# A change to a kernel

A Trainium2 kernel in raw Bass. Each change is traced through the code before it is run; then its result is given, and at the end why.

## The inputs

From the reference program:

~~~python
kernel_name = 'mk_adj_resnorm_d4_adj_r2_b1cbf4'
~~~

The reference program's inputs, by name, type and shape:

~~~text
x: float32 [8, 1024, 128]
adj: float32 [1024, 1024]
L0_gnn_W: float32 [128, 128]
L0_gnn_b_lin: float32 [128]
L0_gnn_b: float32 [128]
L1_gnn_W1: float32 [256, 128]
L1_gnn_b1: float32 [256]
L1_gnn_g1: float32 [256]
L1_gnn_be1: float32 [256]
L1_gnn_W2: float32 [128, 256]
L1_gnn_b2: float32 [128]
L1_gnn_g2: float32 [128]
L1_gnn_be2: float32 [128]
L2_gnn_W: float32 [3, 128, 128]
L2_gnn_bias: float32 [128]
L3_gnn_W: float32 [128, 128]
L3_gnn_a: float32 [256, 1]
~~~

## The kernel

This version passes the check below. Parts that the changes do not touch are left out, as marked.

~~~python
from contextlib import ExitStack
import concourse.bass as bass
from concourse import mybir
P = 128
EPS = 1e-5
NEG = 1e16
BIG = 1e30
NCONST = 8
CLAMP = 1e20
F32, F32R, BF16 = mybir.dt.float32, mybir.dt.float32r, mybir.dt.bfloat16
ALU, ACT = mybir.AluOpType, mybir.ActivationFunctionType
EQ = ALU.is_equal
class Batch:
    def __init__(self, b, n, p, count):
        self.b, self.n, self.p = b, n, p
        known = isinstance(b, int)
        self.prev = not known or b >= 1
        self.cur = not known or 0 <= b < count
        self.nxt = not known or b < count - 1
        self.index = b if known else None
def before(eng, count, body):
    body(Batch(-1, -1, 1, count))
def batches(eng, count, body):
    body(Batch(0, 0, 0, count))
    with eng.Fori(0, (count - 2) // 2) as i:
        body(Batch(i * 2 + 1, i, 1, count))
        body(Batch(i * 2 + 2, i + 1, 0, count))
    body(Batch(count - 1, (count - 1) // 2, 1, count))
def after(eng, count, body):
    body(Batch(count, count // 2, 0, count))
def for_batches(eng, count, body):
    before(eng, count, body)
    batches(eng, count, body)
    after(eng, count, body)
def graph_layers(nc, a, out):
    B, N, C = a["x"].shape
    NT = N // P
    HT = NT // 2
    HN = N // 2
    HB = a["w1t"].shape[1] // P
    assert C == P and NT == 8 and HB == 2 and B % 2 == 0
    with ExitStack() as ctx:
        def sb(name, shape, dt=F32):
            return ctx.enter_context(nc.sbuf_tensor(name, shape, dt))
        def sem(name):
            return ctx.enter_context(nc.semaphore(name))
        X = sb("X", [P, B, NT, C])
        AT = sb("AT", [P, NT, N], F32R)
        agHL = sb("agHL", [P, 2, N], F32R)
        G = sb("G", [P, NT, N], BF16)
        FR = sb("FR", [P, 2, 2, N], F32R)
# ... lines 52 to 78 left out
        def region(kb, size_kb):
            return arena[:, kb * 256:(kb + size_kb) * 256]
        bnst2 = bnst[:].rearrange("p h a b -> p (h a b)")
        xin = a["x"].rearrange("b (t p) c -> p (b t) c", p=P)
        outv = out.rearrange("b (t p) c -> p (b t) c", p=P)
        G2 = G[:].rearrange("p t n -> p (t n)")
        X2 = X[:].rearrange("p b t c -> p (b t c)")
        xs = region(0, 8).rearrange("p (q t c) -> p q t c", q=2, c=C)
        xT = region(8, 4)
        hN = region(12, 8).rearrange("p (q t c) -> p q t c", q=2, c=C)
        T = region(20, 16).rearrange("p (q n) -> p q n", q=4)
        U = region(36, 8).rearrange("p (q n) -> p q n", q=2)
        PT = region(44, 32).rearrange("p (q m n) -> p q m n", q=2, m=NT)
        OT = region(76, 4).rearrange("p (q n) -> p q n", q=2)
        Y = region(80, 4).rearrange("p (q t c) -> p q t c", q=2, c=C)
        Z1 = region(0, 64).rearrange("p (h n) -> p h n", h=HB)
        Z1f = region(0, 64)
        DU, DD = (agHL[:, i].rearrange("p (t n) -> p t n", t=NT) for i in range(2))
        agS = region(72, 8).rearrange("p (q n) -> p q n", q=2)
        UDL = region(32, 24).rearrange("p (q k n) -> p q k n", q=2, k=3)
        zn = region(56, 4)
        diag_tmp = dinvb[:].rearrange("p (t c) -> p t c", c=C)
        Yc = region(60, 4).rearrange("p (t c) -> p t c", c=C)
        xb2 = region(64, 8).rearrange("p (q t c) -> p q t c", q=2, c=C)
        blin, b1c, g1c, be1c, b2c, g2c, be2c = (
            cols[:, 0:1], cols[:, 1:3], cols[:, 3:5], cols[:, 5:7], cols[:, 7:8], cols[:, 8:9], cols[:, 9:10])
        def ps(name, shape):
            return ctx.enter_context(nc.psum_tensor(name, shape, F32))
        psS = [ps("psS0", [P, N]), ps("psS1", [P, N])]
        psT = [ps("psT0", [P, HN]), ps("psT1", [P, HN])]
        psO, psB = ps("psO", [P, HN]), ps("psB", [P, HN])
        consts_in, ident_ok, setup_ok, g_cast, at_cast, tri_ok, h32_ok, wa_ps, wa_ok, g3_ok = (
            sem(n) for n in ("consts_in", "ident_ok", "setup_ok", "g_cast", "at_cast", "tri_ok", "h32_ok",
                             "wa_ps", "wa_ok", "g3_ok"))
        g_in = [sem(f"g_in{i}") for i in range(4)]
        at_in = [sem(f"at_in{i}") for i in range(4)]
        gate, w0_in, w1_ok, dblk_ok, lower_ok, aghi_ok, aglo_ok = (
            sem(n) for n in ("gate", "w0_in", "w1_ok", "dblk_ok", "lower_ok", "aghi_ok", "aglo_ok"))
        diag_ok, dg_ok, dg_l, dg_ln, dg_step, dinv_ok, db_ps, dinvb_ok = (
            sem(n) for n in ("diag_ok", "dg_ok", "dg_l", "dg_ln", "dg_step", "dinv_ok", "db_ps", "dinvb_ok"))
        (ahi_ok, alo_ok, ag_ps, ag_ok, z_ps, z_ok, zst_ok, bn1_mv, bn1_l, bn1_ln, bn1_step, bn1_nw, bn1_ok,
         relu_ok, z2_ps, z2_ok, z2st_ok, bn2_mv, bn2_l, bn2_ln, bn2_step, bn2_nw, bn2_ok) = (
            sem(n) for n in ("ahi_ok alo_ok ag_ps ag_ok z_ps z_ok zst_ok bn1_mv bn1_l bn1_ln bn1_step bn1_nw "
                             "bn1_ok relu_ok z2_ps z2_ok z2st_ok bn2_mv bn2_l bn2_ln bn2_step bn2_nw bn2_ok").split())
        (zn_ok, c_ps, c_y, c_bn, c_mv, c_l, c_ln, c_step, c_nw, c_x, e_hi, e_lo, e_xb, e_ps, e_ok, e_out, e_y,
         e_bn, e_mv, e_l, e_ln, e_step, e_nw, e_x) = (
            sem(n) for n in ("zn_ok c_ps c_y c_bn c_mv c_l c_ln c_step c_nw c_x e_hi e_lo e_xb e_ps e_ok e_out e_y "
                             "e_bn e_mv e_l e_ln e_step e_nw e_x").split())
        def att_semaphores(tag):
            names = ("scores_done mask_done zero_done w_done exp_done tr_done pt_done pv_done ot_done back_done "
                     "bn_done lnexp_done newt_done norm_done xt_ps xt_ok ht_ps hi_ok lo_ok hn_ps hn_ok xb_ok u_ok "
                     "s_ps s_ok sb_ps nm_ok rs_ok mv_ok l_ok newt_step y0_ok").split()
            sems = {n: sem(f"{tag}_{n}") for n in names}
            sems["x_in"] = [sem(f"{tag}_x_in{i}") for i in range(2)]
            sems["out_ok"] = [sem(f"{tag}_out_ok{i}") for i in range(2)]
            return sems
        A0, A3 = att_semaphores("l0"), att_semaphores("l3")
        block = ctx.enter_context(nc.Block())
        def v4(t):
            return t.rearrange("p (t c) -> p t c", c=C)
        def xrow(b, t):
            return X2[:, bass.ds(b * N + t * C, C)]
        def zrow(h, b, c0, n):
            return Z1f[:, bass.ds(b * N + (h * B * N + c0), n)]
        def xall(b):
            return X2[:, bass.ds(b * N, N)]
        def alone(eng):
            eng.sem_inc(gate, 1)
        BACK_AT = {0: (1, 5), 3: (1, 4)}
        Y_AT = {0: (2, 6), 3: (3,6)}
        LN_EXP_AT = {0: (3, 6), 3: (2,5)}
        REFINE_AT = {0: (5, 7), 3: (5,7)}
        NORM_AT = {0: (5, 7), 3: (4,6)}
        def att_pe(pe, L, A):
            def scores(q, r, s):
                hi, lo = FR[:, q, 0], FR[:, q, 1]
                cs = slice(r * P, (r + 1) * P)
                for ch in range(2):
                    o = psS[r % 2][:, ch * HN:(ch + 1) * HN]
                    cc = slice(ch * HN, (ch + 1) * HN)
                    nc.tensor.matmul(o, hi[:, cs], hi[:, cc], start=True, stop=False)
                    nc.tensor.matmul(o, hi[:, cs], lo[:, cc], start=False, stop=False)
                    mm = nc.tensor.matmul(o, lo[:, cs], hi[:, cc], start=False, stop=True)
                mm.then_inc(A["scores_done"], 1)
            def body(k, steps=range(NT)):
                b, p = k.b, k.p
                for r in steps:
                    s = b * NT + r
                    if L == 0 and k.index == B and r == 1:
                        pe.wait_ge(dinv_ok, 1)
                        for t in range(NT):
                            tr = nc.tensor.transpose(psS[0][:, t * P:(t + 1) * P],
                                                     dinv[:, t:t + 1].broadcast_to([P, P]), ident[:])
                        tr.then_inc(db_ps, 1)
                    if L == 0 and (k.cur if r < NT - 1 else k.nxt):
                        if r == NT - 1:
                            pe.wait_ge(A["lo_ok"], b * 2 + 4)
                        if k.prev or (k.cur and r >= 1):
                            pe.wait_ge(A["mask_done"], s)
                        if r < NT - 1:
                            scores(p, r + 1, s + 1)
                        else:
                            scores(1 - p, 0, s + 1)
                    if k.prev and r == 0 or k.cur and r >= 1:
                        tile = (r - 1) % NT
                        pe.wait_ge(A["exp_done"], s)
                        for half in range(2):
                            if k.prev or r >= 2:
                                pe.wait_ge(A["pt_done"], s * 2 - 3 + half)
                            for m in range(HT):
                                blk = half * HT + m
                                tr = nc.tensor.transpose(psT[half][:, m * P:(m + 1) * P],
                                                         T[:, tile % 4, blk * P:(blk + 1) * P], ident[:])
                            tr.then_inc(A["tr_done"], 1)
                    if (k.prev and r <= 4) or (k.cur and r >= 5):
                        j = (r - 1) % 4
                        if j == 0:
                            half_no = b * 2 + (r - 1) // 4 - 1
                            pe.wait_ge(A["pt_done"], b * 16 + (r - 1) * 2)
                            if k.prev:
                                pe.wait_ge(A["ot_done"], half_no)
                            if r == 5:
                                pe.wait_ge(A["hn_ok"], b * 2 + 2)
                        q = p if r >= 5 else 1 - p
                        hq = (((r - 1) // 4) - 1) % 2
                        ms = (2 * j, 2 * j + 1)
                        if L == 3 and 1 <= r <= 4:
                            ms = ((0, 1, 2), (3, 4, 5), (6, 7), ())[j]
                        for m in ms:
                            mm = nc.tensor.matmul(psO[:], hN[:, q, m, :], PT[:, hq, m, :],
                                                  start=(m == 0), stop=(m == NT - 1))
# ... lines 210 to 219 left out
                    if r in BACK_AT[L] and k.prev:
# ... lines 221 to 227 left out
                        elif k.nxt:
                            pe.wait_ge(A["lo_ok"] if L == 0 else A["s_ok"], b * 2 + 4 if L == 0 else b + 2)
                        else:
                            pe.wait_ge(A["y0_ok"], half_no)
                        for t in range(HT):
# ... lines 233 to 237 left out
                    if r in (0, 2):
                        if r == 0:
                            pe.wait_ge(A["x_in"][1 - p], (k.n + (1 if p else 0)) * 16 + 16)
                            if k.cur:
                                pe.wait_ge(A["hn_ok"], b * 2 + 2)
# ... lines 243 to 250 left out
                    if L == 0 and r in (3, 4):
                        if k.index == -1:
                            pe.wait_ge(w0_in, 32)
                        if r == 3:
                            pe.wait_ge(A["xt_ok"], b * 2 + 4)
                        else:
                            pe.wait_ge(A["lo_ok"], b * 2 + 3)
                        nc.tensor.matmul(psB[:], w0[:], xT[:, (r - 3) * HN:(r - 2) * HN],
                                         start=True, stop=True).then_inc(A["ht_ps"], 1)
                    if L == 3 and r == 3:
# ... lines 261 to 265 left out
                    if r in (6, 7):
# ... lines 267 to 270 left out
                        elif k.prev:
                            pe.wait_ge(A["y0_ok"], b * 2)
                        else:
                            pe.wait_ge(A["lo_ok"] if L == 0 else A["s_ok"], b * 2 + 4 if L == 0 else b + 2)
                        for t in range(HT):
                            tt = (r - 6) * HT + t
                            o, xt = psB[:, t * P:(t + 1) * P], xT[:, tt * P:(tt + 1) * P]
                            if L == 0:
                                mm = nc.tensor.transpose(o, xt, ident[:])
                            else:
                                mm = nc.tensor.matmul(o, xt, w3[:], start=True, stop=True)
                        mm.then_inc(A["hn_ps"], 1)
            return body
        def att_act(act, L, A):
            def aux(b, p, r, cur):
                if r in (0, 2):
                    act.wait_ge(A["xt_ps"], b * 2 + 3 + r // 2)
                    if r == 0 and cur:
                        act.wait_ge(A["hn_ps"], b * 2 + 2)
                    nc.scalar.copy(xT[:, r // 2 * HN:(r // 2 + 1) * HN], psB[:]).then_inc(A["xt_ok"], 1)
                if L == 0 and r in (3, 4):
                    act.wait_ge(A["ht_ps"], b * 2 + r)
                    nc.scalar.activation(FR[:, 1 - p, 0, (r - 3) * HN:(r - 2) * HN], psB[:], ACT.Identity,
                                         bias=blin).then_inc(A["hi_ok"], 1)
                if L == 3 and r == 3:
                    act.wait_ge(A["s_ps"], b + 2)
                    nc.scalar.copy(scol[:, 1 - p, :, :].rearrange("p t k -> p (t k)"),
                                   psB[:, 0:NT * 4]).then_inc(A["s_ok"], 1)
                if r in (6, 7):
                    act.wait_ge(A["hn_ps"], b * 2 + r - 3)
                    nc.scalar.copy(hN[:, 1 - p, (r - 6) * HT:(r - 5) * HT, :], v4(psB[:])).then_inc(A["hn_ok"], 1)
            def ln_exp(b, r):
                h = LN_EXP_AT[L].index(r)
                half_no = b * 2 - 2 + h
                act.wait_ge(A["mv_ok"], half_no + 1)
                nc.scalar.activation(newt[:, h, 0, 0:HT], mv[:, h, 0:HT, 1], ACT.Ln,
                                     bias=epsc[:]).then_inc(A["l_ok"], 1)
                act.wait_ge(A["l_ok"], half_no + 1)
                nc.scalar.activation(newt[:, h, 1, 0:HT], newt[:, h, 0, 0:HT], ACT.Exp,
                                     scale=-0.5).then_inc(A["lnexp_done"], 1)
            def exponentials(b, p, r):
                if L == 3 and r % 2 == 0:
                    act.wait_ge(A["nm_ok"], b * HT + r // 2 + 1)
                act.wait_ge(A["w_done"], b * NT + r + 1)
                i = p * NT + r
                nc.scalar.activation(T[:, r % 4, :], T[:, r % 4, :], ACT.Exp, bias=negmax[:, i:i + 1],
                                     scale=-1.0, accum_out=sums[:, i:i + 1]).then_inc(A["exp_done"], 1)
            def body(k, steps=range(NT)):
                b, p = k.b, k.p
                for r in steps:
# ... lines 321 to 330 left out
                    if k.prev and r == 0 or k.cur and r >= 1:
# ... lines 332 to 335 left out
                        for half in range(2):
                            act.wait_ge(A["tr_done"], s * 2 - 1 + half)
                            nc.scalar.copy(PT[:, hq, half * HT:(half + 1) * HT, j * P:(j + 1) * P],
                                           v4(psT[half][:])).then_inc(A["pt_done"], 1)
                    if k.cur:
                        exponentials(b, p, r)
                    if k.prev and r in LN_EXP_AT[L]:
                        ln_exp(b, r)
                    if k.prev and r in (0, 4 if L == 0 else 3):
                        h = 1 if r else 0
                        half_no = b * 2 - 2 + h
                        act.wait_ge(A["pv_done"], half_no + 1)
                        nc.scalar.copy(OT[:, h, :], psO[:]).then_inc(A["ot_done"], 1)
                    if k.prev and r in NORM_AT[L]:
                        h = NORM_AT[L].index(r)
# ... lines 351 to 353 left out
                        for t in range(HT):
                            o = xrow(b - 1, h * HT + t) if L == 0 else Y[:, h, t, :]
                            n = nc.scalar.activation(o, Y[:, h, t, :], ACT.Identity, bias=nbias[:, h, t:t + 1],
                                                     scale=rstd[:, h, t:t + 1])
                        n.then_inc(A["norm_done"], 1)
# ... lines 359 to 376 left out
                    if L == 0 and k.index == B and r == 1:
                        act.wait_ge(A0["scores_done"], B * NT)
                        scaled_hi(act, 1, 1)
            return body
        def att_dve(dve, L, A):
            def body(k):
                b, p = k.b, k.p
                for r in range(NT):
# ... lines 385 to 417 left out
                    if L == 3 and (k.cur and r >= 1 or k.prev and r == 0):
                        q, rl = (p, r - 1) if r else (1 - p, NT - 1)
                        dve.wait_ge(A["u_ok"], s)
                        nc.vector.scalar_tensor_tensor(T[:, rl % 4, :], T[:, rl % 4, :], scol[:, q, rl, 0:1],
# ... lines 422 to 432 left out
                    if L == 0 and k.nxt and r in (4, 5):
                        cs = slice((r - 4) * HN, (r - 3) * HN)
                        dve.wait_ge(A["hi_ok"], b * 2 + r - 1)
                        nc.vector.scalar_tensor_tensor(FR[:, 1 - p, 1, cs], psB[:], blin,
                                                       FR[:, 1 - p, 0, cs].bitcast(F32), ALU.add,
                                                       ALU.subtract).then_inc(A["lo_ok"], 1)
                    if k.prev and r == 1:
# ... lines 440 to 465 left out
                    if k.prev and r in REFINE_AT[L]:
# ... lines 467 to 469 left out
                        refine(dve, mv[:, h, 0:HT, 1], mv[:, h, 0:HT, 0], newt[:, h, :, 0:HT], rstd[:, h, 0:HT],
                               nbias[:, h, 0:HT], A["newt_step"], half_no, A["newt_done"])
            return body
        def degrees(dve):
            for t in range(NT):
                nc.vector.tensor_tensor_reduce(diag_tmp[:, t, :], G[:, t, t * P:(t + 1) * P], ident[:], 1.0, 0.0,
                                               ALU.mult, ALU.add, deg[:, 2, t:t + 1]).then_inc(diag_ok, 1)
            dve.wait_ge(diag_ok, NT)
            nc.vector.scalar_tensor_tensor(deg[:, 3, :], deg[:, 2, :], 1.0, deg[:, 1, :], ALU.add,
                                           ALU.add).then_inc(dg_ok, 1)
            dve.wait_ge(dg_ok, 1)
            nc.vector.tensor_tensor(deg[:, 3, :], deg[:, 3, :], deg[:, 0, :], ALU.subtract).then_inc(dg_ok, 1)
        def scaled_hi(act, b, p):
            act.wait_ge(A0["norm_done"], b * 2 + 2)
            alone(act)
            for t in range(NT):
                h = nc.scalar.activation(FR[:, p, 0, t * P:(t + 1) * P], xrow(b, t), ACT.Copy, scale=dinv[:, t:t + 1])
            h.then_inc(ahi_ok, 1)
        def scaled_lo(dve, b, p):
            dve.wait_ge(ahi_ok, b + 1)
            alone(dve)
            for t in range(NT):
                lo = nc.vector.scalar_tensor_tensor(FR[:, p, 1, t * P:(t + 1) * P], xrow(b, t), dinv[:, t:t + 1],
                                                    FR[:, p, 0, t * P:(t + 1) * P].bitcast(F32), ALU.mult,
                                                    ALU.subtract)
            lo.then_inc(alo_ok, 1)
        def refine(dve, var, mean, tmp, y_out, nb_out, step, turn, done, eps=EPS):
            y0, q, f = tmp[:, 1], tmp[:, 2], tmp[:, 3]
            nc.vector.tensor_tensor(q, y0, y0, ALU.mult).then_inc(step, 1)
            dve.wait_ge(step, turn * 4 + 1)
            nc.vector.scalar_tensor_tensor(f, var, eps, q, ALU.add, ALU.mult).then_inc(step, 1)
            dve.wait_ge(step, turn * 4 + 2)
            nc.vector.tensor_scalar(q, f, -0.5, 1.5, ALU.mult, ALU.add).then_inc(step, 1)
            dve.wait_ge(step, turn * 4 + 3)
            nc.vector.tensor_tensor(y_out, y0, q, ALU.mult).then_inc(step, 1)
            dve.wait_ge(step, turn * 4 + 4)
            nc.vector.scalar_tensor_tensor(nb_out, mean, -1.0, y_out, ALU.mult, ALU.mult).then_inc(done, 1)
        def out_banks(k):
            return psT if k.index == B else (psO, psB)
        @block.sync
        def _(sp):
# ... lines 511 to 528 left out
            def l0(k):
                if k.nxt and k.index not in (-1, 0):
                    sp.wait_ge(A0["xt_ps"], k.b * 2)
                    sp.wait_ge(A0["xb_ok"], k.b)
                    sp.dma_start(xs[:, 1 - k.p], xin[:, bass.ds((k.b + 1) * NT, NT), :]).then_inc(
                        A0["x_in"][1 - k.p], 16)
            for_batches(sp, B, l0)
            def l3(k):
                if k.nxt:
                    sp.wait_ge(e_x, k.b + 2)
                    alone(sp)
                    if k.prev:
                        sp.wait_ge(A3["xt_ps"], k.b * 2)
                    alone(sp)
                    sp.dma_start(xs[:, 1 - k.p].rearrange("p t c -> p (t c)"), xall(k.b + 1)).then_inc(
                        A3["x_in"][1 - k.p], 16)
# ... lines 545 to 548 left out
        def _(pool):
# ... lines 550 to 555 left out
            def h_sum(k):
                for q in range(2):
                    pool.wait_ge(A0["lo_ok"], k.b * 2 + 3 + q)
                    cs = slice(q * HN, (q + 1) * HN)
                    nc.gpsimd.tensor_tensor(xT[:, cs], FR[:, 1 - k.p, 0, cs].bitcast(F32),
                                            FR[:, 1 - k.p, 1, cs].bitcast(F32), ALU.add).then_inc(h32_ok, 1)
            before(pool, B, h_sum)
            pool.wait_ge(consts_in, 16 * NCONST)
# ... lines 564 to 566 left out
            def l0(k):
                if k.nxt:
                    h_sum(k)
                if k.index == 0:
                    for t in range(NT):
                        pool.wait_ge(at_cast, t + 1)
                        dblk = AT[:, t, t * P:(t + 1) * P]
                        nc.gpsimd.tensor_tensor(dblk, dblk.bitcast(F32), ident[:], ALU.add).then_inc(tri_ok, 1)
                    pool.wait_ge(tri_ok, NT)
                for bb, par in ([(0, 0)] if k.index == 0 else []) + ([(k.b + 1, 1 - k.p)] if k.nxt else []):
                    pool.wait_ge(A0["xt_ps"], bb * 2 + 2)
                    nc.gpsimd.tensor_tensor(v4(xall(bb)), xs[:, par], bias0[:].unsqueeze(1).broadcast_to([P, NT, C]),
                                            ALU.add).then_inc(A0["xb_ok"], 1)
            batches(pool, B, l0)
            pool.wait_ge(ag_ps, 2 * B)
            pool.wait_ge(z_ps, 4 * B)
            for t in range(NT):
                blk = AT[:, t, t * P:(t + 1) * P]
                nc.gpsimd.affine_select(out=DU[:, t, :], in_=blk.bitcast(F32), compare_op=ALU.is_gt, fill=0.0, base=0,
                                        pattern=[[-1, P]], channel_multiplier=1).then_inc(dblk_ok, 1)
                nc.gpsimd.tensor_tensor(DD[:, t, :], blk.bitcast(F32), ident[:], ALU.subtract).then_inc(dblk_ok, 1)
                pool.wait_ge(dblk_ok, 2 * t + 2)
                nc.gpsimd.affine_select(out=blk, in_=blk.bitcast(F32), compare_op=ALU.is_gt, fill=0.0, base=0,
                                        pattern=[[1, P]], channel_multiplier=-1).then_inc(lower_ok, 1)
                nc.gpsimd.affine_select(out=DD[:, t, :], in_=DD[:, t, :].bitcast(F32), compare_op=EQ, fill=0.0,
                                        base=0, pattern=[[-1, P]], channel_multiplier=1).then_inc(lower_ok, 1)
            def l2(k):
                if k.nxt:
                    pool.wait_ge(c_x, k.b + 2)
                    if k.prev:
                        pool.wait_ge(e_bn, k.b * NT)
                        pool.wait_ge(e_x, k.b)
                    nc.gpsimd.tensor_tensor(xb2[:, 1 - k.p], v4(xall(k.b + 1)),
                                            bias2[:].unsqueeze(1).broadcast_to([P, NT, C]), ALU.add).then_inc(e_xb, 1)
            for_batches(pool, B, l2)
            def l3(k):
                if not k.cur:
                    return
                for r in range(NT):
                    s = k.b * NT + r
                    pool.wait_ge(A3["mask_done"], s + 1)
                    if k.prev or r >= 2:
                        pool.wait_ge(A3["w_done"], s - 1)
                    alone(pool)
                    nc.gpsimd.tensor_scalar(U[:, r % 2, :], T[:, r % 4, :], 0.2, scol[:, k.p, r, 1:2],
                                            ALU.mult, ALU.add).then_inc(A3["u_ok"], 1)
            for_batches(pool, B, l3)
        @block.tensor
        def _(pe):
            pe.wait_ge(ident_ok, 1)
            for_batches(pe, B, att_pe(pe, 0, A0))
            pe.wait_ge(consts_in, 16 * NCONST)
            zbanks = (psT[0], psT[1], psO, psB)
            def l1a(k):
                b, p = k.b, k.p
                if k.cur:
                    pe.wait_ge(alo_ok, b + 1)
                    if k.index == 0:
                        pe.wait_ge(tri_ok, NT)
                        pe.wait_ge(w1_ok, 2)
                    if k.prev:
                        pe.wait_ge(ag_ok, b * 2)
                    for q in range(2):
                        for m in range(NT):
                            for part in range(2):
                                mm = nc.tensor.matmul(psS[p][:, q * HN:(q + 1) * HN], FR[:, p, part, m * P:(m + 1) * P],
                                                      AT[:, m, q * HN:(q + 1) * HN], start=(m == 0 and part == 0),
                                                      stop=(m == NT - 1 and part == 1))
                        mm.then_inc(ag_ps, 1)
                if k.prev:
                    pe.wait_ge(z_ok, b * 4)
                    for i in range(4):
                        h, q = i % 2, i // 2
                        pe.wait_ge(aglo_ok, b * 2 - 1 + q)
                        for wp, part in ((0, 0), (0, 1), (1, 0)):
                            mm = nc.tensor.matmul(zbanks[i][:], w1HL[:, wp, h * P:(h + 1) * P],
                                                  agHL[:, part, q * HN:(q + 1) * HN], start=(wp == part),
                                                  stop=(wp == 1))
                        mm.then_inc(z_ps, 1)
            for_batches(pe, B, l1a)
            pe.wait_ge(z_ok, 4 * B + 3)
            nc.tensor.matmul(psO[:, 0:2], w3t[:], acol[:], start=True, stop=True).then_inc(wa_ps, 1)
            def l1b(k):
                if not k.cur:
                    return
                b, p = k.b, k.p
                if k.prev:
                    pe.wait_ge(z2_ok, b * 2)
                for q in range(2):
                    pe.wait_ge(relu_ok, b * 4 + q * 2 + 2)
                    for h in range(HB):
                        mm = nc.tensor.matmul(psS[p][:, q * HN:(q + 1) * HN], w2t[:, h, :],
                                              zrow(h, b, q * HN, HN), start=(h == 0), stop=(h == HB - 1))
                    mm.then_inc(z2_ps, 1)
            for_batches(pe, B, l1b)
            def adj_part(p, banks, diag, ranges, upper):
                for q in range(2):
                    first = True
                    for m in (range(NT - 1, -1, -1) if upper else range(NT)):
                        c0, c1 = ranges(m, q)
                        for part in range(2):
                            x_m = FR[:, p, part, m * P:(m + 1) * P]
                            if c1 > c0:
                                mm = nc.tensor.matmul(banks(c0, c1), x_m, AT[:, m, c0:c1], start=first, stop=True,
                                                      skip_group_check=True)
                                first = False
                        for part in range(2):
                            x_m = FR[:, p, part, m * P:(m + 1) * P]
                            if diag is not None and m // HT == q:
                                mm = nc.tensor.matmul(banks(m * P, (m + 1) * P), x_m, diag[:, m, :], start=first,
                                                      stop=True, skip_group_check=True)
                                first = False
                mm.then_inc(e_ps, 1)
            def psd(c0, c1):
                return psT[c0 // HN][:, c0 % HN:c0 % HN + c1 - c0]
            def l2(k):
                b, p = k.b, k.p
                def z2_rows():
                    if k.nxt:
                        pe.wait_ge(zn_ok, b + 2)
                        if k.prev:
                            pe.wait_ge(e_y, b * 2)
                        for t in range(NT):
                            tr = nc.tensor.transpose((psO if t < HT else psB)[:, t % HT * P:(t % HT + 1) * P],
                                                     zn[:, t * P:(t + 1) * P], ident[:])
                        tr.then_inc(c_ps, 1)
                def upper():
                    if k.cur:
                        pe.wait_ge(e_lo, b + 1)
                        if k.index == 0:
                            pe.wait_ge(lower_ok, 2 * NT)
                        if k.prev:
                            pe.wait_ge(e_ok, b * 3 - 2)
                        adj_part(p, lambda c0, c1: psS[0][:, c0:c1], DU,
                                 lambda m, q: (q * HN, min(m * P, (q + 1) * HN)), True)
                if k.index == 0:
                    upper()
                    z2_rows()
                else:
                    z2_rows()
                    upper()
                if k.prev:
                    pe.wait_ge(e_ok, b * 3)
                    if k.nxt:
                        pe.wait_ge(c_y, b * 2 + 4)
                    elif k.index == B - 1:
                        pe.wait_ge(e_y, b * 2)
                    ob = out_banks(k)
                    for t in range(NT):
                        for j, w in enumerate((1, 2, 0)):
                            mm = nc.tensor.matmul(ob[t // HT][:, t % HT * P:(t % HT + 1) * P],
                                                  UDL[:, 1 - p, j, t * P:(t + 1) * P], wl2[:, w, :],
                                                  start=(j == 0), stop=(j == 2))
                    mm.then_inc(e_out, 1)
                if k.cur:
                    if k.prev:
                        pe.wait_ge(e_ok, b * 3)
                    adj_part(p, lambda c0, c1: psS[1][:, c0:c1], None,
                             lambda m, q: (max(m * P, q * HN), (q + 1) * HN), False)
                    adj_part(p, psd, DD, lambda m, q: (0, 0), False)
            l3, first = att_pe(pe, 3, A3), Batch(-1, -1, 1, B)
            before(pe, B, l2)
            batches(pe, B, l2)
            pe.wait_ge(e_y, 2 * B)
            pe.wait_ge(e_ok, 3 * B - 2)
            l3(first, range(3))
            after(pe, B, l2)
            l3(first, range(3, NT))
            pe.wait_ge(e_y, 2 * B + 2)
            batches(pe, B, l3)
            after(pe, B, l3)
        @block.scalar
        def _(act):
            act.preload_act_table_set("natural_log_exp_and_others")
            for_batches(act, B, att_act(act, 0, A0))
            def ln_exp(src, tmp, bias, l, l_value, done):
                nc.scalar.activation(tmp[:, 0], src, ACT.Ln, bias=bias).then_inc(l, 1)
                act.wait_ge(l, l_value)
                nc.scalar.activation(tmp[:, 1], tmp[:, 0], ACT.Exp, scale=-0.5).then_inc(done, 1)
            zbanks = (psT[0], psT[1], psO, psB)
            act.sem_inc(z_ok, 4)
            def l1a(k):
                b, p = k.b, k.p
                if k.prev:
                    for q in range(2):
                        act.wait_ge(ag_ok, b * 2 + 1 + q)
                        alone(act)
                        nc.scalar.copy(agHL[:, 0, q * HN:(q + 1) * HN],
                                       agS[:, 1 - p, q * HN:(q + 1) * HN]).then_inc(aghi_ok, 1)
                if k.nxt and k.index not in (-1, 0):
                    act.wait_ge(ag_ps, b * 2)
                    scaled_hi(act, b + 1, 1 - p)
                if k.prev:
                    for i in range(4):
                        h, q = i % 2, i // 2
                        act.wait_ge(z_ps, b * 4 - 3 + i)
                        alone(act)
                        nc.scalar.activation(zrow(h, b - 1, q * HN, HN), zbanks[i][:], ACT.Identity,
                                             bias=b1c[:, h:h + 1]).then_inc(z_ok, 1)
            for_batches(act, B, l1a)
            act.wait_ge(bn1_mv, 1)
            ln_exp(bnmv[:, :, 1], newt[:, 0, :, 0:HB], epsc[:], bn1_l, 1, bn1_ln)
            act.wait_ge(bn1_ok, 2)
            def l1b(k):
                b, p = k.b, k.p
                if k.nxt:
                    for i in range(2 * HB):
                        z = zrow(i % HB, b + 1, i // HB * HN, HN)
                        nc.scalar.activation(z, z, ACT.Relu, bias=bnsc[:, 1, i % HB:i % HB + 1],
                                             scale=bnsc[:, 0, i % HB:i % HB + 1]).then_inc(relu_ok, 1)
            for_batches(act, B, l1b)
            act.wait_ge(bn2_mv, 1)
            ln_exp(bnmv[:, 0:1, 1], newt[:, 0, :, 0:1], epsc[:], bn2_l, 1, bn2_ln)
            def norm(b, src, i, done):
                for t in range(NT):
                    n = nc.scalar.activation(xrow(b, t), src[:, t, :], ACT.Identity, bias=nbias[:, i, t:t + 1],
                                             scale=rstd[:, i, t:t + 1])
                n.then_inc(done, 1)
            def l2(k):
                b, p = k.b, k.p
                if k.nxt:
                    act.wait_ge(c_mv, b + 2)
                    ln_exp(mv[:, 0, :, 1], newt[:, 0], epsc[:], c_l, b + 2, c_ln)
                    act.wait_ge(c_x, b + 2)
                    if k.cur:
                        act.wait_ge(e_ps, b * 3) if k.prev else None
                    alone(act)
                    nc.scalar.copy(FR[:, 1 - p, 0, :], xall(b + 1)).then_inc(e_hi, 1)
                if k.cur:
                    act.wait_ge(e_ps, b * 3 + 1)
                    nc.scalar.copy(UDL[:, p, 0, :], psS[0][:]).then_inc(e_ok, 1)
                if k.prev:
                    act.wait_ge(e_mv, b)
                    ln_exp(mv[:, 1, :, 1], newt[:, 1], epsc[:], e_l, b, e_ln)
                if k.cur:
                    act.wait_ge(e_ps, b * 3 + 2)
                    nc.scalar.copy(UDL[:, p, 1, :], psS[1][:]).then_inc(e_ok, 1)
                    act.wait_ge(e_ps, b * 3 + 3)
                    for q in range(2):
                        n = nc.scalar.copy(UDL[:, p, 2, q * HN:(q + 1) * HN], psT[q][:])
                    n.then_inc(e_ok, 1)
                if k.prev and k.index not in (B - 1, B):
                    act.wait_ge(e_nw, b)
                    alone(act)
                    norm(b - 1, xb2[:, 1 - p], 1, e_x)
            l3, first = att_act(act, 3, A3), Batch(-1, -1, 1, B)
            before(act, B, l2)
            batches(act, B, l2)
            l3(first, range(4))
            act.wait_ge(e_nw, B - 1)
            norm(B - 2, xb2[:, (B - 2) % 2], 1, e_x)
            after(act, B, l2)
            l3(first, range(4, NT))
            batches(act, B, l3)
            after(act, B, l3)
        @block.vector
        def _(dve):
            for_batches(dve, B, att_dve(dve, 0, A0))
            dve.sem_inc(ag_ok, 2)
            dve.sem_inc(z2_ok, 2)
            dve.sem_inc(e_y, 2)
            def l1a(k):
                b, p = k.b, k.p
                if k.prev:
                    for q in range(2):
                        cs = slice(q * HN, (q + 1) * HN)
                        dve.wait_ge(ag_ps, b * 2 - 1 + q)
                        nc.vector.tensor_tensor(agS[:, 1 - p, cs], psS[1 - p][:, cs], dinvb[:, cs],
                                                ALU.mult).then_inc(ag_ok, 1)
                    for q in range(2):
                        cs = slice(q * HN, (q + 1) * HN)
                        dve.wait_ge(aghi_ok, b * 2 - 1 + q)
                        nc.vector.tensor_tensor(agHL[:, 1, cs], agS[:, 1 - p, cs], agHL[:, 0, cs].bitcast(F32),
                                                ALU.subtract).then_inc(aglo_ok, 1)
                if k.nxt and k.index not in (-1, 0):
                    scaled_lo(dve, b + 1, 1 - p)
                for bb in {B - 1: (), B: (B - 2, B - 1)}.get(k.index, (b - 1,) if k.prev else ()):
                    for i in range(4):
                        h, q = i % 2, i // 2
                        dve.wait_ge(z_ok, bb * 4 + 5 + i)
                        nc.vector.bn_stats(bnst2[:, bass.ds(bb * 12 + h * 12 * B + q * 6, 6)],
                                           zrow(h, bb, q * HN, HN)).then_inc(zst_ok, 1)
            for_batches(dve, B, l1a)
            def bn_affine(n, gamma, beta, mv_done, ln_done, step, nw, ok, i):
                for h in range(n):
                    m = nc.vector.bn_aggr(bnmv[:, h, :], bnst[:, h].rearrange("p a b -> p (a b)"))
                m.then_inc(mv_done, 1)
                dve.wait_ge(mv_done, 1)
                dve.wait_ge(ln_done, 1)
                refine(dve, bnmv[:, 0:n, 1], bnmv[:, 0:n, 0], newt[:, 0, :, 0:n], bnsc[:, 4, 0:n], bnsc[:, 5, 0:n],
                       step, 0, nw, EPS)
                dve.wait_ge(nw, 1)
                nc.vector.tensor_tensor(bnsc[:, i, 0:n], bnsc[:, 4, 0:n], gamma, ALU.mult).then_inc(ok, 1)
                nc.vector.tensor_tensor(bnsc[:, i + 1, 0:n], bnsc[:, 5, 0:n], gamma, ALU.mult).then_inc(nw, 1)
                dve.wait_ge(nw, 2)
                nc.vector.tensor_tensor(bnsc[:, i + 1, 0:n], bnsc[:, i + 1, 0:n], beta, ALU.add).then_inc(ok, 1)
            dve.wait_ge(zst_ok, 4 * B)
            bn_affine(HB, g1c, be1c, bn1_mv, bn1_ln, bn1_step, bn1_nw, bn1_ok, 0)
            def l1b(k):
                if not k.cur:
                    return
                g_row = G2[:, bass.ds(k.b * N, N)]
                nc.vector.tensor_scalar(g_row, g_row, 0.0, BIG, EQ, ALU.mult).then_inc(g3_ok, 1)
                for q in range(2):
                    dve.wait_ge(z2_ps, k.b * 2 + 1 + q)
                    alone(dve)
                    nc.vector.tensor_scalar(zrow(0, k.b, q * HN, HN), psS[k.p][:, q * HN:(q + 1) * HN], b2c, None,
                                            ALU.add).then_inc(z2_ok, 1)
                for q in range(2):
                    dve.wait_ge(z2_ok, k.b * 2 + 3 + q)
                    nc.vector.bn_stats(bnst2[:, bass.ds(k.b * 12 + q * 6, 6)],
                                       zrow(0, k.b, q * HN, HN)).then_inc(z2st_ok, 1)
            dve.wait_ge(wa_ps, 1)
            for col, src, scale in ((0, 0, -1.0), (1, 0, -0.2), (2, 1, -1.0), (3, 1, -0.2)):
                nc.vector.tensor_scalar(wa[:, col:col + 1], psO[:, src:src + 1], scale, None,
                                        ALU.mult).then_inc(wa_ok, 1)
            for_batches(dve, B, l1b)
            dve.wait_ge(z2st_ok, 2 * B)
            bn_affine(1, g2c, be2c, bn2_mv, bn2_ln, bn2_step, bn2_nw, bn2_ok, 2)
            dve.wait_ge(bn2_ok, 2)
            def l2(k):
                b, p = k.b, k.p
                def layer_stats(src, i, turn, y_sem, y_value, bn, mv_done):
                    for t in range(NT):
                        dve.wait_ge(y_sem, y_value + t // HT)
                        nc.vector.bn_stats(stats[:, i, t, :], src[:, t, :]).then_inc(bn, 1)
                    dve.wait_ge(bn, turn * NT + NT)
                    alone(dve)
                    for t in range(NT):
                        m = nc.vector.bn_aggr(mv[:, i, t, :], stats[:, i, t, :])
                    m.then_inc(mv_done, 1)
                if k.nxt:
                    if k.cur:
                        dve.wait_ge(c_ps, b + 1)
                    nc.vector.tensor_scalar(zn[:], zrow(0, b + 1, 0, N), bnsc[:, 2, 0:1], bnsc[:, 3, 0:1], ALU.mult,
                                            ALU.add).then_inc(zn_ok, 1)
                    dve.wait_ge(c_ps, b + 2)
                    if k.cur:
                        dve.wait_ge(c_x, b + 1)
                    for h in range(2):
                        nc.vector.tensor_tensor(Yc[:, h * HT:(h + 1) * HT, :].rearrange("p t c -> p (t c)"),
                                                (psO, psB)[h][:], X2[:, bass.ds((b + 1) * N + h * HN, HN)],
                                                ALU.add).then_inc(c_y, 1)
                    layer_stats(Yc, 0, b + 1, c_y, b * 2 + 3, c_bn, c_mv)
# ... lines 911 to 927 left out
                if k.nxt:
                    dve.wait_ge(c_x, b + 2)
                    dve.wait_ge(e_hi, b + 2)
                    nc.vector.tensor_tensor(FR[:, 1 - p, 1, :], xall(b + 1), FR[:, 1 - p, 0, :].bitcast(F32),
                                            ALU.subtract).then_inc(e_lo, 1)
                if k.prev:
# ... lines 934 to 948 left out
def kernel(x, adj, L0_gnn_W, L0_gnn_b_lin, L0_gnn_b, L1_gnn_W1, L1_gnn_b1, L1_gnn_g1, L1_gnn_be1, L1_gnn_W2,
# ... lines 950 to 953 left out
    def lay(v):
        return np.ascontiguousarray(np.asarray(v))
    cols = np.concatenate([np.asarray(v).reshape(-1, P) for v in (
        L0_gnn_b_lin, L1_gnn_b1, L1_gnn_g1, L1_gnn_be1, L1_gnn_b2, L1_gnn_g2, L1_gnn_be2)])
# ... lines 958 to 965 left out
    aps = {n: nc.dram_tensor(f"{n}_dram", v.shape, mybir.dt.from_np(v.dtype), kind="ExternalInput").ap()
           for n, v in arrays.items()}
    out = nc.dram_tensor("out_dram", x.shape, F32, kind="ExternalOutput").ap()
    graph_layers(nc, aps, out)
    r = run_bass_kernel_spmd(nc, [{f"{n}_dram": v for n, v in arrays.items()}], core_ids=[0])
    return r.results[0]["out_dram"]
~~~

## The check

Each version is built for the chip and then run in the instruction-level simulator with its race detector on. The run must end, and the outputs must be finite and agree with the reference within bounds. A version can fail by a data race, a semaphore race, a deadlock, NaN or inf, wrong values, a read of memory that it has not written, or a refusal by the build. The simulator fills memory that was never written with NaN and refuses most reads of bytes that still belong to an earlier tile.

## Change 1, to the kernel above

~~~diff
--- before.py
+++ after.py
@@ -142,6 +142,8 @@
             return Z1f[:, bass.ds(b * N + (h * B * N + c0), n)]
         def xall(b):
             return X2[:, bass.ds(b * N, N)]
+        def parts(k):
+            return FR[:, B % 2] if k.index == B else agHL
         def alone(eng):
             eng.sem_inc(gate, 1)
         BACK_AT = {0: (1, 5), 3: (1, 4)}
@@ -634,13 +636,13 @@
                                                       stop=(m == NT - 1 and part == 1))
                         mm.then_inc(ag_ps, 1)
                 if k.prev:
-                    pe.wait_ge(z_ok, b * 4)
                     for i in range(4):
                         h, q = i % 2, i // 2
+                        pe.wait_ge(z_ok, b * 4 - 3 + i)
                         pe.wait_ge(aglo_ok, b * 2 - 1 + q)
                         for wp, part in ((0, 0), (0, 1), (1, 0)):
                             mm = nc.tensor.matmul(zbanks[i][:], w1HL[:, wp, h * P:(h + 1) * P],
-                                                  agHL[:, part, q * HN:(q + 1) * HN], start=(wp == part),
+                                                  parts(k)[:, part, q * HN:(q + 1) * HN], start=(wp == part),
                                                   stop=(wp == 1))
                         mm.then_inc(z_ps, 1)
             for_batches(pe, B, l1a)
@@ -751,17 +753,17 @@
                     for q in range(2):
                         act.wait_ge(ag_ok, b * 2 + 1 + q)
                         alone(act)
-                        nc.scalar.copy(agHL[:, 0, q * HN:(q + 1) * HN],
+                        nc.scalar.copy(parts(k)[:, 0, q * HN:(q + 1) * HN],
                                        agS[:, 1 - p, q * HN:(q + 1) * HN]).then_inc(aghi_ok, 1)
                 if k.nxt and k.index not in (-1, 0):
                     act.wait_ge(ag_ps, b * 2)
                     scaled_hi(act, b + 1, 1 - p)
-                if k.prev:
+                for bb in {B - 1: (), B: (B - 2, B - 1)}.get(k.index, (b - 1,) if k.prev else ()):
                     for i in range(4):
                         h, q = i % 2, i // 2
-                        act.wait_ge(z_ps, b * 4 - 3 + i)
+                        act.wait_ge(z_ps, bb * 4 + 1 + i)
                         alone(act)
-                        nc.scalar.activation(zrow(h, b - 1, q * HN, HN), zbanks[i][:], ACT.Identity,
+                        nc.scalar.activation(zrow(h, bb, q * HN, HN), zbanks[i][:], ACT.Identity,
                                              bias=b1c[:, h:h + 1]).then_inc(z_ok, 1)
             for_batches(act, B, l1a)
             act.wait_ge(bn1_mv, 1)
@@ -836,7 +838,7 @@
                     for q in range(2):
                         cs = slice(q * HN, (q + 1) * HN)
                         dve.wait_ge(aghi_ok, b * 2 - 1 + q)
-                        nc.vector.tensor_tensor(agHL[:, 1, cs], agS[:, 1 - p, cs], agHL[:, 0, cs].bitcast(F32),
+                        nc.vector.tensor_tensor(parts(k)[:, 1, cs], agS[:, 1 - p, cs], parts(k)[:, 0, cs].bitcast(F32),
                                                 ALU.subtract).then_inc(aglo_ok, 1)
                 if k.nxt and k.index not in (-1, 0):
                     scaled_lo(dve, b + 1, 1 - p)
~~~

### Trace

**1. The hunks, in order.**
- New helper `parts(k)`: gives `FR[:, B % 2]` when `k.index == B`, otherwise `agHL`. It touches buffers FR and agHL.
- PE `l1a`: the single `pe.wait_ge(z_ok, b * 4)` becomes a per-bank `pe.wait_ge(z_ok, b * 4 - 3 + i)`. The moving operand comes from `parts(k)`. It touches z_ok and the banks psT0, psT1, psO, psB.
- ACT `l1a`: the hi copy goes to `parts(k)[:, 0, ...]`. The z evacuation of batch B-2 moves from trip B-1 to trip B, with indices rewritten in `bb`. It touches z_ps, z_ok and Z1.
- DVE `l1a`: the lo part reads and writes `parts(k)`.

**2. Shapes and names.**
agHL is `[P, 2, N]` F32R. FR is `[P, 2, 2, N]` F32R, so `FR[:, B % 2]` is `[P, 2, N]` F32R. The assertion `B % 2 == 0` makes the index 0. The existing line `hi, lo = FR[:, q, 0], FR[:, q, 1]` followed by `hi[:, cs]` shows that such a slice is sliced again, and `.bitcast(F32)` is already applied to slices of FR. Dtype and memory match agHL, so ACT, DVE and PE operands stay legal. Inside the `Fori`, `known` is false and `k.index` is None, so `parts` gives agHL and `.get(None, ...)` gives `(b - 1,)`. Trips -1 and 0 have `prev` false and give `()`. The batch at index B has p = 0.

**3. Does the new z_ok number name the right bank?**
`act.sem_inc(z_ok, 4)` sets 4. The evacuation of batch bb, bank i, then brings it to `4*bb + 5 + i`, as DVE's unchanged wait `bb * 4 + 5 + i` also says. On trip b PE overwrites bank i, last filled by batch b-2, so it needs 4(b-2)+5+i = 4b-3+i. That is the new wait.
- b = 1: waits of 1, 2, 3, 4, all met by the initial 4. The values 1 to 4 arrive in one increment, so PE passes at the same moment as the old wait of 4.
- b = 2: waits of 5 to 8, one per evacuation of batch 0.
- b = B: waits of 4B-3 to 4B, the evacuations of batch B-2.

Only ACT raises z_ok, and its queue is strict FIFO, so each value means one particular activation.

**4. Does the finer wait let PE and ACT collide in a PSUM bank?**
PE may now write zbanks[0] while ACT reads zbanks[1]. psT0, psT1, psO and psB are each `[P, HN]` with HN = 512 fp32, which is 2 KiB, one bank each; psS0 and psS1 take two banks each, eight in all. PSUM collisions go by bank and quadrant per the Trainium skill, so different banks are safe. For the same bank, ACT reads after z_ps, attached to the last matmul, and PE rewrites after z_ok, attached to the read.

On the first trip, are layer 0's last readers of these banks finished? Beyond z_ok, PE waits `aglo_ok >= b * 2 - 1 + q`. This follows a DVE subtract behind `aghi_ok`, from an ACT copy behind all of layer 0's ACT work, and the DVE instruction itself is behind all of layer 0's DVE work. That wait stands before each matmul group, bank 0 included.

**5. The removed ACT wait on trip B-1.**
Previously ACT waited on z_ps for batch B-2 on trip B-1, and that wait was what kept trip B's hi copy from overwriting agHL while PE still read it for z of B-2. Now trip B-1 runs no evacuation. Does trip B then overwrite live agHL?

At index B the copy goes to `FR[:, 0, 0]` instead, and DVE's lo goes to `FR[:, 0, 1]`. Nothing on trip B writes agHL. On trip B-1 the copy into agHL follows trip B-2's evacuation of batch B-3, whose z_ps waits cover every z matmul of B-3. So the missing wait has no victim in agHL.

**6. Is FR[:, 0] free on trip B?**
FR[:, 0] holds scaled x of even batches, the last of them B-2 (written on trip B-3 through `scaled_hi(act, b + 1, 1 - p)` and `scaled_lo`). Its last readers are PE's aggregation matmuls for B-2, which raise ag_ps to 2B-2.

ACT's copy waits `ag_ok >= 2B + 1 + q`. ag_ok starts at 2, so 2B+1 is DVE's first product for batch B-1, itself behind `ag_ps >= 2B - 1`. PE matmuls complete in program order, so B-2's aggregation has finished. The aggregation of B-1 may still run its q = 1 half while FR[:, 0] is written, but it reads `FR[:, p]` with p = 1: disjoint. DVE's earlier accesses to FR[:, 0] lie behind alo_ok, then PE, then ag_ps.

**7. Readers of FR[:, 0] on trip B, and later writers.**
ACT hi → aghi_ok (2B-1+q) → DVE lo, which reads `parts(k)[:, 0, cs]` → aglo_ok (2B-1+q) → PE. Every count is one per half per batch, as before. The producing and consuming name is `parts(k)` on all three engines with index B.

The next writer is layer 2's `nc.scalar.copy(FR[:, 1 - p, 0, :], xall(b + 1))` on trip -1, slot 0. It waits c_mv, behind both batch norms, behind `zst_ok >= 4B`, hence all z_ok and all z_ps. PE is done with FR[:, 0]. Pool's DU and DD writes into agHL still wait `z_ps >= 4B`, which covers the last agHL matmuls.

**8. Is there a cycle on the last trips?**
Trip B-1 on PE: aggregation of B-1 needs `alo_ok >= B` and `ag_ok >= 2B - 2`; both come from trip B-2 or earlier work. Then z of B-2 needs `z_ok >= 4(B-1)-3+i`, which is batch B-3, evacuated on ACT trip B-2, and aglo of B-2. ACT trip B-1 does the hi copies and ends. DVE trip B-1 does product, lo and no stats.

Trip B: DVE forms the product of B-1 from ag_ps, with no need of z. ACT copies hi, then waits `z_ps >= 4(B-2)+1+i`, already due from PE trip B-1. It raises z_ok to 4B-3+i, releasing PE's z of B-1 bank by bank. ACT then waits `z_ps >= 4(B-1)+1+i`. DVE does lo before its stats, so aglo does not wait on z_ok. PE needs only bank i of B-2, evacuated before ACT waits for B-1. No engine waits on a later item of its partner.

**9. Are all batches evacuated once, with the right numbers?**
The default trips give bb = b-1 for 0 to B-3, and trip B gives B-2 and B-1. The old wait `b*4-3+i` with b = bb+1 is 4bb+1+i, matching the new line. The total of z_ok is 4+4B. PE's later `z_ok >= 4 * B + 3` is batch B-1, i = 2, which is psO, the bank it then writes. DVE's stats already skip trip B-1 and take both batches on trip B.

**10. Left-out lines.**
Parts of att_act and att_dve are not shown. They run on the trips of layers 0 and 3, which steps 4 and 7 separate from the moved accesses by in-order queues and semaphores.

**11. Weighing.**
No fault was found. The riskiest new access is the write of `FR[:, 0]` on trip B; `act.wait_ge(ag_ok, b * 2 + 1 + q)` behind `dve.wait_ge(ag_ps, b * 2 - 1 + q)` closes it. The forecast is that the version passes.

Verdict before the run: it passes the check (chance of passing: 93 in 100).

### Result

The version passed the check.

## Why change 1 passed

A near version deadlocked:

~~~text
DeadlockException: Deadlock detected!
simulate(): machine quiescent with 5 timeline(s) still parked — deadlock:
  Core 0: PE waits for ACT, ACT waits for PE.
  The program has branches, so an instruction said to be still to come may never run.
  Core 0: PE is stuck at I-1621 (RegisterAlu, just before kernel.py:644): z_ok (Sem138) is 4 and must be >= 5. ACT I-3946 (Activation, kernel.py:766) would add 1, but comes 2 instructions after I-3939, where ACT is stuck; 15 more instructions would add to it.
[cut]
~~~

From that version to this one:

~~~diff
--- before.py
+++ after.py
@@ -639,5 +639,5 @@
                     for i in range(4):
                         h, q = i % 2, i // 2
-                        pe.wait_ge(z_ok, b * 4 + 1 + i)
+                        pe.wait_ge(z_ok, b * 4 - 3 + i)
                         pe.wait_ge(aglo_ok, b * 2 - 1 + q)
                         for wp, part in ((0, 0), (0, 1), (1, 0)):
~~~

The weakest place is the per-bank wait in PE's `l1a`, `pe.wait_ge(z_ok, b * 4 - 3 + i)`. `act.sem_inc(z_ok, 4)` starts the semaphore at 4, and evacuating batch bb, bank i brings it to 4·bb + 5 + i. On trip b PE refills a bank last holding batch b-2, so the value due is 4(b-2) + 5 + i = 4b - 3 + i. Trip 1 asks 1 to 4, all met by the initial 4.

The near version asks `b * 4 + 1 + i`, the evacuation of batch b-1: the very batch PE is about to compute. At b = 1, i = 0 that is 5, and the message reads "z_ok (Sem138) is 4 and must be >= 5". ACT is stuck two instructions before the activation that would add 1. The part of the message printed here does not name ACT's wait; it is likely `act.wait_ge(z_ps, bb * 4 + 1 + i)`, which only PE's blocked matmuls can meet.

The other risk is ACT's evacuation moved off trip B-1. Trip B writes `FR[:, 0]` instead of agHL, and `act.wait_ge(ag_ok, b * 2 + 1 + q)` puts that write after the last read of the slot. The deciding rule, that a wait must count the bank's previous evacuation, comes from the code; the message confirms the count.

On a chip. No chip run of this version is shown, and a pass in the simulator leaves that open.

The trace in hindsight. Step 3 decided it: it recounted z_ok from the initial 4 and found that 4b-3+i names the evacuation of batch b-2, exactly the number the near version gets wrong. Steps 5 and 6 close the second risk, the dropped wait and the new FR write, and step 8 the last two trips. Step 10 leaves the unprinted parts of att_act and att_dve open; the pass settles that doubt for the simulator's run only.

To carry over. When one wait for all banks is split into a wait per bank, recount from the semaphore's initial value which trip's release each number names: it must be the bank's previous use, not the use about to be produced.
